# A change to a kernel

A Trainium2 kernel in raw Bass. Each change is traced through the code before it is run; then its result is given, and at the end why.

## The inputs

From the reference program:

~~~python
kernel_name = 'mk_decoder_preln_d2_seqx_r8_f68a12'
~~~

The reference program's inputs, by name, type and shape:

~~~text
x: float32 [32, 64, 256]
ctx_512: float32 [32, 64, 64]
L0_attn_W_Q: float32 [16, 256, 128]
L0_attn_W_K: float32 [16, 256, 128]
L0_attn_W_V: float32 [16, 256, 128]
L0_attn_W_O: float32 [16, 128, 256]
L0_attn_b_Q: float32 [16, 128]
L0_attn_b_K: float32 [16, 128]
L0_attn_b_V: float32 [16, 128]
L0_attn_b_O: float32 [256]
L0_ffn_ln1_w: float32 [256]
L0_ffn_ln2_w: float32 [256]
L0_ffn_Wq: float32 [256, 256]
L0_ffn_Wk: float32 [256, 256]
L0_ffn_Wv: float32 [256, 256]
L0_ffn_Wo: float32 [256, 256]
L0_ffn_A: float32 [256, 16]
L0_ffn_B: float32 [16, 1024]
L0_ffn_W_in_base: float32 [1024, 256]
L0_ffn_W_up_base: float32 [1024, 256]
L0_ffn_W_down: float32 [256, 1024]
L1_attn_W_mem: float32 [256, 288]
L1_attn_conv_k: float32 [4, 1, 288]
L1_attn_W_q: float32 [256, 512]
L1_attn_theta: float32 [1, 1, 32, 8, 8]
L1_attn_decay_slopes: float32 [28]
L1_attn_anchor_slopes: float32 [4]
L1_attn_score_scale: float32 [32]
L1_attn_W_re: float32 [32, 8, 48]
L1_attn_W_im: float32 [32, 8, 48]
L1_attn_norm_scale: float32 [1, 1, 32, 8]
L1_attn_W_out: float32 [768, 256]
L1_xattn_q_norm_w: float32 [256]
L1_xattn_k_norm_w: float32 [64]
L1_xattn_w_out: float32 [256, 256]
L1_ffn_gate_W_packed: int32 [2048, 128]
L1_ffn_gate_scales: float32 [2048, 8]
L1_ffn_up_W_packed: int32 [2048, 128]
L1_ffn_up_scales: float32 [2048, 8]
L1_ffn_down_W_packed: int32 [256, 1024]
L1_ffn_down_scales: float32 [256, 64]
~~~

## The kernel

This version passes the check below. Parts that the changes do not touch are left out, as marked.

~~~python
from contextlib import ExitStack
import numpy as np
import concourse.bass as bass
from concourse import mybir
STAGES = "123456"
ALU = mybir.AluOpType
ACT = mybir.ActivationFunctionType
F32 = mybir.dt.float32
F32R = mybir.dt.float32r
I32 = mybir.dt.int32
AX_X = mybir.AxisListType.X
P = 128
B, S, D = 32, 64, 256
TOK = B * S
NT = TOK // P
NC = D // P
EPS_LN = 1e-5
# ... lines 18 to 24 stand in the diff
    for name, n in sizes:
        out[name] = (at, n)
        at += n
    return out, at
def constants():
    cols, width = constant_columns()
    c = np.zeros((P, width), np.float32)
    def put(name, a):
        at, n = cols[name]
        c[:, at:at + n] = np.asarray(a, np.float32).reshape(P, n) if np.ndim(a) else a
    p = np.arange(P)
    put("ident", np.eye(P))
    put("tri", (p[:, None] <= p[None, :]) & (p[:, None] // S == p[None, :] // S))
    seen = np.arange(S)[None, :] <= (p % S)[:, None]
    put("mask_L0", np.where(seen, BIG, -1e5 * np.sqrt(128.0)))
# ... lines 40 to 45 stand in the diff
    put("rope_cos", np.concatenate([np.cos(ang), np.cos(ang)], 1))
    put("rope_sin", np.concatenate([-np.sin(ang), np.sin(ang)], 1))
    l = np.arange(512) % S
    put("age", np.where(p[:, None] < 28, -(S - 1 - l)[None, :], -l[None, :]))
    put("blk_k", p[:, None] // 8 == np.arange(16)[None, :])
    put("eps_ln", EPS_LN)
# ... lines 52 to 59 left out
def run_steps(eng, n, parts, unroll=2, head=None):
    last = max(lag for _, lag in parts)
    if head is None:
        head = unroll * (1 + -(-(last + 2) // unroll))
    turns = (n - head) // unroll
    if turns < 2:
        head, turns = n + last, 0
    def step(s):
        for part, lag in parts:
# ... lines 69 to 81 left out
def wait(eng, sem, value):
    if isinstance(value, int) and value <= 0:
        return
    eng.wait_ge(sem, value)
# ... lines 86 to 89 left out
        self.nc, self.ins, self.ctx = nc, ins, ctx
        self.cols, width = constant_columns()
# ... lines 92 to 95 left out
    def c(self, name, rows=P):
        at, n = self.cols[name]
        return self.const[0:rows, at:at + n]
class Room:
# ... lines 100 to 103 left out
    def sb(self, name, shape, dt=F32):
        return self.ctx.enter_context(self.nc.sbuf_tensor(f"{self.tag}_{name}", shape, dt))
    def ps(self, name, shape):
        return self.ctx.enter_context(self.nc.psum_tensor(f"{self.tag}_{name}", shape, F32))
    def sems(self, *names):
        made = [Room.kept.enter_context(self.nc.semaphore(f"{self.tag}_{n}")) for n in names]
        Room.used += made
        return made
def run_stage(core, stage):
    nc = core.nc
    with ExitStack() as ctx:
        Room.kept, Room.used = ctx, []
        stage(core)
        block = ctx.enter_context(nc.Block())
        numbers = sorted(s.num for s in Room.used)
        @block.sync
        def _(sp):
            first = 0
            for n in range(1, len(numbers) + 1):
# ... lines 123 to 129 stand in the diff
        stats, ready = core.stats, core.stats_ready
        core.stats_ready = False
        std = room.sb("std", [P, NT])
        half = room.sb("half", [P, NT])
        square = room.sb("square", [P, NT])
        root = room.sb("root", [P, NT])
        inv = room.sb("inv", [P, NT])
        stats_done, mv_done, std_done, rstd_done, square_done, root_done, inv_done = room.sems(
            "stats_done", "mv_done", "std_done", "rstd_done", "square_done", "root_done", "inv_done")
        block = ctx.enter_context(nc.Block())
        if prefetch:
# ... lines 141 to 146 stand in the diff
                for t in range(NT):
                    nc.vector.bn_stats(stats[:, t, :], core.x[:, t, :]).then_inc(stats_done, 1)
                dve.wait_ge(stats_done, NT)
            for t in range(NT):
                nc.vector.bn_aggr(mv[:, t, :], stats[:, t, :]).then_inc(mv_done, 1)
            dve.wait_ge(std_done, 1)
            nc.vector.reciprocal(rstd[:, :], std[:, :]).then_inc(rstd_done, 1)
# ... lines 154 to 157 left out
            nc.vector.tensor_tensor(half[:, :], mv[:, :, 1], rstd[:, :], ALU.mult).then_inc(square_done, 1)
            dve.wait_ge(square_done, 1)
            nc.vector.tensor_tensor(square[:, :], half[:, :], rstd[:, :], ALU.mult).then_inc(square_done, 1)
            dve.wait_ge(root_done, 1)
            nc.vector.reciprocal(inv[:, :], root[:, :]).then_inc(inv_done, 1)
            dve.wait_ge(inv_done, 1)
            nc.vector.tensor_tensor(factor[:, :], inv[:, :], rstd[:, :], ALU.mult).then_inc(inv_done, 1)
        @block.scalar
        def _(act):
            act.wait_ge(mv_done, NT)
            nc.scalar.activation(std[:, :], mv[:, :, 1], ACT.Sqrt, bias=core.c("eps_ln")).then_inc(std_done, 1)
            if rms_eps is not None:
                act.wait_ge(square_done, 2)
                nc.scalar.activation(root[:, :], square[:, :], ACT.Sqrt, bias=core.c(rms_eps)).then_inc(root_done, 1)
PARTS = ((0, 0), (0, 1), (1, 0))
def split_tokens(core, parts, mv, factor, tag, column_step=1, beside=None):
    nc = core.nc
    with ExitStack() as ctx:
        room = Room(nc, ctx, tag)
        xn = room.sb("xn", [P, 4, D])
        turned = room.ps("turned", [P, 4, 512])
        xn_done, turned_done, high_done, low_done = room.sems("xn_done", "turned_done", "high_done", "low_done")
        block = ctx.enter_context(nc.Block())
        def rows(t):
            return turned[:, t % 4, 0:D].rearrange("p (c q) -> p c q", c=NC)
        @block.vector
        def _(dve):
# ... lines 185 to 188 left out
            for t in range(NT):
                if t >= 4:
                    dve.wait_ge(turned_done, t - 3)
                nc.vector.tensor_scalar(xn[:, t % 4, :], core.x[:, t, :], mv[:, t, 0:1], factor[:, t:t + 1],
                                        ALU.subtract, ALU.mult).then_inc(xn_done, 1)
# ... lines 194 to 199 left out
            def _(pool):
                beside(pool)
        @block.scalar
        def _(act):
            for t in range(NT):
                act.wait_ge(turned_done, t + 1)
                nc.scalar.activation(parts[:, 0, :, t, :], rows(t), ACT.Copy).then_inc(high_done, 1)
        @block.tensor
        def _(pe):
            for t in range(NT):
                pe.wait_ge(xn_done, t + 1)
                wait(pe, low_done, t - 3)
                for c in range(NC):
                    cols = slice(c, D, 2) if column_step == 2 else slice(c * P, (c + 1) * P)
                    last = nc.tensor.transpose(turned[:, t % 4, c * P:(c + 1) * P], xn[:, t % 4, cols],
                                               core.c("ident"))
                last.then_inc(turned_done, 1)
def stage_L0_attention(core):
    nc, ins = core.nc, core.ins
    H, E = 16, 128
    G = 4
    TG = NT // G
    U = H * G
    SCALE = float(1.0 / np.sqrt(np.float32(E)))
    with ExitStack() as octx:
        oroom = Room(nc, octx, "s1")
        xnT = oroom.sb("xnT", [P, 2, NC, NT, P], F32R)
        mv = oroom.sb("mv", [P, NT, 2])
        rstd = oroom.sb("rstd", [P, NT])
# ... lines 229 to 234 left out
        (w_in0, w_in1, bias_in0, bias_in1, bo_in, o_full, w_low, wv_in, wv_low) = oroom.sems(
            "w_in0", "w_in1", "bias_in0", "bias_in1", "bo_in", "o_full", "w_low", "wv_in", "wv_low")
        w_in, bias_in = (w_in0, w_in1), (bias_in0, bias_in1)
        def load(sp, h, rnd, slot):
# ... lines 239 to 261 left out
        with ExitStack() as ctx:
# ... lines 263 to 266 left out
            sc = room.sb("sc", [P, TG, S])
            ex = room.sb("ex", [P, TG, S])
            mx = room.sb("mx", [P, TG])
            sm = room.sb("sm", [P, TG])
            rs = room.sb("rs", [P, TG])
            prob = room.sb("prob", [P, TG, P])
            probT = room.sb("probT", [P, TG * P])
# ... lines 274 to 277 left out
            s_ps = room.ps("s_ps", [P, 512])
            pT_ps = room.ps("pT_ps", [P, 512])
            z_ps = room.ps("z_ps", [P, 512])
            o_ps = room.ps("o_ps", [P, 2, 512])
# ... lines 282 to 289 left out
            def _(sp):
                run_steps(sp, H, [(lambda h, rnd, slot: None if isinstance(h, int) and h < 2 else load(sp, h, rnd, slot),
                                   0)], unroll=2)
            @block.tensor
            def _(pe):
                def weights(slot, part, m, c):
                    return w_parts[:, slot, part, m, c * E:(c + 1) * E]
                def values(u, g, half):
# ... lines 298 to 307 left out
                def project(u, rnd, k):
                    g, slot = k % G, k // G
# ... lines 310 to 326 left out
                def scores(u, rnd, k):
# ... lines 328 to 336 left out
                def turn(u, rnd, k):
                    pe.wait_ge(prob_done, u + 1)
                    wait(pe, pT_out, u)
                    for t in range(TG):
                        last = nc.tensor.transpose(pT_ps[:, t * P:(t + 1) * P], prob[:, t, :], core.c("ident"))
                    last.then_inc(pT_full, 1)
                def weigh(u, rnd, k):
                    pe.wait_ge(pT_out, u + 1)
                    pe.wait_ge(v_out, u + k % G + (2 if k < G else -2))
                    wait(pe, z_low, u)
                    for t in range(TG):
                        last = nc.tensor.matmul(z_ps[:, t * P:(t + 1) * P], v[:, k % G, t, k // G, :],
                                                probT[:, t * P:(t + 1) * P], start=True, stop=True)
                    last.then_inc(z_full, 1)
# ... lines 351 to 361 left out
            def _(act):
                def split_high(u, rnd, k):
                    if k % G != 1:
                        return
                    slot = k // G
# ... lines 367 to 377 left out
                def exponent(u, rnd, k):
                    act.wait_ge(shifted, u + 1)
                    nc.scalar.activation(ex[:, :, :], sc[:, :, :], ACT.Exp, scale=SCALE).then_inc(exped, 1)
                def probT_copy(u, rnd, k):
                    act.wait_ge(pT_full, u + 1)
                    nc.scalar.activation(probT[:, :], pT_ps[:, :], ACT.Copy).then_inc(pT_out, 1)
# ... lines 384 to 388 left out
                    def part(u, rnd, k):
                        if k >= G:
                            return
                        act.wait_ge(v_full, u + k + half + 1)
                        nc.scalar.activation(v[:, k, 2 * half:2 * half + 2, :, :],
                                             v_ps[:, :].rearrange("p (t h e) -> p t h e", t=2, h=2), ACT.Copy) \
                            .then_inc(v_out, 1)
# ... lines 396 to 404 left out
            def _(pool):
                def split_low(h, rnd, slot):
                    pool.wait_ge(w_high, h + 1)
                    nc.gpsimd.tensor_tensor(w_parts[:, slot, 1, :, :], w_raw[:, slot, :, :], w_parts[:, slot, 0, :, :],
                                            ALU.subtract).then_inc(w_low, 1)
                    if slot == 0:
                        pool.wait_ge(wv_high, rnd + 1)
                        nc.gpsimd.tensor_tensor(wv_parts[:, 1, :, :, :], wv_raw[:, :, :, :], wv_parts[:, 0, :, :, :],
                                                ALU.subtract).then_inc(wv_low, 1)
                run_steps(pool, H, [(split_low, 0)])
            @block.vector
            def _(dve):
                nc.vector.memset(prob[:, :, :], 0.0).then_inc(zeroed, 1)
                dve.wait_ge(zeroed, 1)
# ... lines 419 to 421 left out
                last.then_inc(zeroed, 1)
                dve.wait_ge(zeroed, 2)
                def z_low_part(u, rnd, k):
                    dve.wait_ge(z_high, u + 1)
                    nc.vector.scalar_tensor_tensor(out=zT[:, 1, :], in0=z_ps[:, :], scalar=bias[:, k // G, 2:3],
                                                   in1=zT[:, 0, :], op0=ALU.add, op1=ALU.subtract).then_inc(z_low, 1)
                def shift(u, rnd, k):
                    dve.wait_ge(s_full, u + 1)
# ... lines 430 to 433 left out
                    nc.vector.tensor_reduce(mx[:, :], sc[:, :, :], AX_X, ALU.max).then_inc(maxed, 1)
                    dve.wait_ge(maxed, u + 1)
                    nc.vector.tensor_tensor(sc[:, :, :], sc[:, :, :], mx[:, :].unsqueeze(2).to_broadcast([P, TG, S]),
                                            ALU.subtract).then_inc(shifted, 1)
                def add_out(u, rnd, k):
                    dve.wait_ge(o_full, u + 1)
# ... lines 440 to 447 left out
                def normalise(u, rnd, k):
                    dve.wait_ge(exped, u + 1)
                    nc.vector.tensor_reduce(sm[:, :], ex[:, :, :], AX_X, ALU.add).then_inc(summed, 1)
                    dve.wait_ge(summed, u + 1)
                    nc.vector.reciprocal(rs[:, :], sm[:, :]).then_inc(inverted, 1)
                    dve.wait_ge(inverted, u + 1)
                    for b in range(2):
                        rows = slice(b * S, (b + 1) * S)
                        last = nc.vector.tensor_tensor(prob[rows, :, b * S:(b + 1) * S], ex[rows, :, :],
                                                       rs[rows, :].unsqueeze(2).to_broadcast([S, TG, S]), ALU.mult)
                    last.then_inc(prob_done, 1)
                run_steps(dve, U, [(shift, 3), (normalise, 3), (z_low_part, 4), (add_out, 5)], unroll=8)
                core.stats_ready = True
# ... lines 461 to 640 stand in the diff
    H, E, R = 16, 16, 16
    PAIRS = H // 2
    KV = H if own else 4
    with ExitStack() as ctx:
        room = Room(nc, ctx, tag)
        zt = room.sb("zt", [P, 2, NC, P])
# ... lines 647 to 649 left out
        vrow = room.sb("vrow", [P, 2, 2, KV * E])
        qT = room.sb("qT", [P, 2, NC, P])
        kbd = room.sb("kbd", [P, 2, NC, 2, 2, S])
        vbd = room.sb("vbd", [P, 2, 2, PAIRS if own else KV, 2, E])
        sc = room.sb("sc", [P, H, S])
        ex = room.sb("ex", [P, 2, H, S])
        mx = room.sb("mx", [P, H])
        sm = room.sb("sm", [P, H])
        rs = room.sb("rs", [P, 2, H])
        probT = room.sb("probT", [P, 2, PAIRS // 2, P])
        att = room.sb("att", [P, 2, D])
        attT = room.sb("attT", [P, NC, P])
        th = room.sb("th", [R, P])
        s_ps = room.ps("s_ps", [P, 4, 512])
        pT_ps = room.ps("pT_ps", [P, 512])
# ... lines 665 to 667 left out
        o_ps, f_ps = of_ps[:, 0:D], of_ps[:, D:2 * D]
        def upto(n):
            return min(n, NT) if isinstance(n, int) else n
        (ready, y_done, y_added, v_in0, v_in1, qk_full, v_full, q_out, kbd_done, vbd_done, s_full, masked, maxed,
         shifted, exped, summed, inverted, pT_full, pT_out, o_full, att_done, aT_full, aT_out, f_full, tanhed,
         f_out, zeroed) = room.sems(
# ... lines 674 to 676 left out
        v_in = (v_in0, v_in1)
        block = ctx.enter_context(nc.Block())
        if not own:
            @block.sync
            def _(sp):
                def load(i, rnd, slot):
                    wait(sp, vbd_done, i - 1)
                    for half in range(2):
                        sp.dma_start(vrow[half * S:(half + 1) * S, slot, :, :],
                                     ins["ctx_512"].rearrange("b k d -> k b d")[:, bass.ds(i * 2, 2), :]) \
                            .then_inc(v_in[slot], 16)
                run_steps(sp, NT, [(load, 0)])
        @block.vector
        def _(dve):
            nc.vector.memset(vbd[:, :, :, :, :, :], 0.0).then_inc(zeroed, 1)
# ... lines 692 to 712 left out
            def spread_values(i, rnd, k):
# ... lines 714 to 717 left out
                for half in range(2):
                    rows = slice(half * S, (half + 1) * S)
# ... lines 720 to 726 left out
            def shift(i, rnd, k):
# ... lines 728 to 739 left out
            def denominators(i, rnd, k):
                dve.wait_ge(exped, i + 1)
                wait(dve, att_done, i - 1)
                nc.vector.tensor_reduce(sm[:, :], ex[:, k, :, :], AX_X, ALU.add).then_inc(summed, 1)
                dve.wait_ge(summed, i + 1)
                nc.vector.reciprocal(rs[:, k, :], sm[:, :]).then_inc(inverted, 1)
            def attended(i, rnd, k):
# ... lines 747 to 810 left out
        def _(act):
# ... lines 812 to 819 left out
            def exponent(i, rnd, k):
                act.wait_ge(shifted, i + 1)
                wait(act, pT_full, 2 * (i - 1))
                wait(act, summed, i - 1)
                nc.scalar.activation(ex[:, k, :, :], sc[:, :, :], ACT.Exp, scale=0.25).then_inc(exped, 1)
            def probT_copy(half):
                def part(i, rnd, k):
                    act.wait_ge(pT_full, 2 * i + half + 1)
                    nc.scalar.activation(probT[:, half, :, :], pT_ps[:, :].rearrange("p (b q) -> p b q", q=P),
                                         ACT.Copy).then_inc(pT_out, 1)
                return part
# ... lines 831 to 842 left out
        def _(pe):
# ... lines 844 to 867 left out
                    nc.tensor.transpose(qk_ps[:, c * P:(c + 1) * P], zt[:, k, c, :], core.c("ident"))
# ... lines 869 to 872 left out
            def scores(i, rnd, k):
# ... lines 874 to 943 left out
def feed_forward(core, tag, zT, gate_w, up_w, down_w, F, kind, mod=None, prepare=None, stats=False):
    nc = core.nc
    FC = F // P
    G = 4
    TG = NT // G
    U = G * FC
    with ExitStack() as ctx:
        room = Room(nc, ctx, tag)
# ... lines 952 to 956 left out
        o_ps = room.ps("o_ps", [P, TG, 512])
# ... lines 958 to 960 left out
        block = ctx.enter_context(nc.Block())
# ... lines 962 to 977 left out
            def part(u, rnd, f):
                if isinstance(u, int) and u < FC:
                    for j in ((0, 1, 2, 3) if u == 0 else (u + 3,)):
                        if j <= FC:
                            work(eng, j)
            return [(part, 0)]
        @block.sync
        def _(sp):
            if prepare:
                prepare.load(sp)
# ... lines 988 to 1057 left out
        def _(pool):
            def low(u, rnd, f):
                pool.wait_ge(high_done, u + 1)
                wait(pool, used, u - 1)
                nc.gpsimd.tensor_tensor(hid_parts[:, f % 2, 1, :], hid[:, f % 2, :], hid_parts[:, f % 2, 0, :],
                                        ALU.subtract).then_inc(low_done, 1)
            run_steps(pool, U, (step_of(prepare.gpsimd, pool) if prepare else []) + [(low, 0)], unroll=FC)
def stage_L0_ffn(core):
    nc, ins = core.nc, core.ins
    F, R = 1024, 16
    with ExitStack() as ctx:
        room = Room(nc, ctx, "s3")
        mv = room.sb("mv", [P, NT, 2])
        rstd = room.sb("rstd", [P, NT])
        factor = room.sb("factor", [P, NT])
# ... lines 1073 to 1086 left out
        high_done, low_done, zeroed = room.sems("high_done", "low_done", "zeroed")
# ... lines 1088 to 1105 left out
            def _(pe):
                pe.wait_ge(w_in, 16 * (len(loads) + 4))
                for ci in range(NC):
                    for co in range(NC):
                        last = nc.tensor.matmul(wa_ps[:, ci, 0:R], w["wo"][:, co, ci * P:(ci + 1) * P],
                                                w["A"][:, co, :], start=(co == 0), stop=(co == NC - 1))
                last.then_inc(wa_full, 1)
# ... lines 1113 to 1151 left out
        core.stats_ready = True
def stage_L1_attention(core):
    nc, ins = core.nc, core.ins
    K, KQ, M, H = 32, 4, 8, 8
# ... lines 1156 to 1158 left out
    GROUPS, TG = 4, NT // 4
# ... lines 1160 to 1167 left out
        oroom = Room(nc, octx, "s4")
        mv = oroom.sb("mv", [P, NT, 2])
        rstd = oroom.sb("rstd", [P, NT])
# ... lines 1171 to 1184 left out
            xT = room.sb("xT", [P, 2, NC, NT, P], F32R)
# ... lines 1186 to 1391 left out
            o_ps = room.ps("o_ps", [P, 512])
# ... lines 1393 to 1455 left out
                def add(u, i, half):
                    if half == 0:
                        return
                    dve.wait_ge(o_full, i + 1)
                    nc.vector.tensor_tensor(core.x[:, bass.ds(i, 1), :], core.x[:, bass.ds(i, 1), :],
                                            o_ps[:, D:2 * D].unsqueeze(1), ALU.add).then_inc(added, 1)
# ... lines 1462 to 1526 left out
                        last = nc.tensor.transpose(o_ps[:, n_ * P:(n_ + 1) * P], outs[:, half, n_, :], core.c("ident"))
# ... lines 1528 to 1558 left out
def stage_L1_cross(core):
    nc, ins = core.nc, core.ins
    KV, E = 4, 16
    W = KV * E
    with ExitStack() as ctx:
        room = Room(nc, ctx, "s5")
        mv = room.sb("mv", [P, NT, 2])
        rstd = room.sb("rstd", [P, NT])
        factor = room.sb("factor", [P, NT])
# ... lines 1568 to 1570 left out
        with ExitStack() as sctx:
# ... lines 1572 to 1580 left out
            def load_context(sp):
                sp.dma_start(raw[:, :, :], ins["ctx_512"].rearrange("(t b) k d -> (b k) t d", b=2)) \
                    .then_inc(loaded, 16)
                sp.dma_start(kw[:, :], ins["L1_xattn_k_norm_w"].rearrange("(a n) -> a n", a=1).to_broadcast([P, W])) \
                    .then_inc(loaded, 16)
                sp.dma_start(qw[:, :], ins["L1_xattn_q_norm_w"].rearrange("(a n) -> a n", a=1).to_broadcast([P, D])) \
                    .then_inc(loaded, 16)
                sp.dma_start(wo[:, :, :], ins["L1_woT"].rearrange("(c p) n -> p c n", p=P)).then_inc(loaded, 16)
# ... lines 1589 to 1591 left out
            def _(act):
                act.wait_ge(step_done, 2)
                nc.scalar.activation(root[:, :], ss[:, :], ACT.Sqrt, bias=core.c("eps_rms5"), scale=1.0 / W) \
                    .then_inc(rooted, 1)
# ... lines 1596 to 1619 left out
                nc.vector.tensor_tensor(kf, kf, core.c("rope_cos").unsqueeze(1).to_broadcast([P, NT * KV, E]),
                                        ALU.mult).then_inc(step_done, 1)
# ... lines 1622 to 1624 left out
class Dequantised:
    def __init__(self, nc, room, ins, F, minus_4, minus_12):
        self.nc, self.ins, self.pieces = nc, ins, 2 * F // D
# ... lines 1628 to 1630 left out
        self.scale = room.sb("scale", [P, 2, 3, D])
# ... lines 1632 to 1635 left out
        self.half = room.sb("half", [P, 2, 3, D])
# ... lines 1637 to 1651 left out
    def load(self, sp, steps=None):
        for k in steps or range(2, self.pieces // 2):
            wait(sp, self.scaled, 2 * (k - 1))
            sp.dma_start(self.packed[:, k % 2, :, :], self.ins["codes"][k]).then_inc(self.arrived[k % 2], 16)
            sp.dma_start(self.scale[:, k % 2, :, :], self.ins["scale_rows"][k]).then_inc(self.arrived[k % 2], 16)
    def vector(self, dve, j):
# ... lines 1658 to 1675 left out
        if j:
            j -= 1
            s = j % 2
            dve.wait_ge(self.summed, j + 1)
# ... lines 1680 to 1685 left out
    def scalar(self, act, j):
        nc = self.nc
        if j < self.pieces:
# ... lines 1689 to 1693 left out
            nc.scalar.activation(self.over6[:, s, :, :], self.code[:, s, :, :], ACT.Relu, bias=self.minus_12,
                                 scale=2.0).then_inc(self.overs, 1)
        if j:
            j -= 1
            act.wait_ge(self.full_done, j + 1)
            nc.scalar.activation(self.filled(0, j), self.over[:, j % 2, :, :], ACT.Copy).then_inc(self.high_done, 1)
    def gpsimd(self, pool, j):
        nc = self.nc
        if j < self.pieces:
            s = j % 2
            pool.wait_ge(self.overs, 2 * (j + 1))
            nc.gpsimd.tensor_tensor(self.over[:, s, :, :], self.over[:, s, :, :], self.over6[:, s, :, :], ALU.add) \
                .then_inc(self.summed, 1)
# ... lines 1707 to 1714 left out
def stage_L1_ffn(core):
    nc, ins = core.nc, core.ins
    F = 2048
    with ExitStack() as ctx:
        room = Room(nc, ctx, "s6")
        mv = room.sb("mv", [P, NT, 2])
        rstd = room.sb("rstd", [P, NT])
        zT = room.sb("zT", [P, 2, NC, NT, P], F32R)
        w = Dequantised(nc, Room(nc, ctx, "s6w"), ins, F, core.c("minus_4"), core.c("minus_12"))
        token_stats(core, mv, rstd, "s6n", prefetch=w.first_loads)
        split_tokens(core, zT, mv, rstd, "s6t", column_step=2)
        feed_forward(core, "s6f", zT, w.gate, w.up, w.down, F, ACT.Gelu_apprx_tanh, prepare=w)
def columns_by_parity(a):
    return a.reshape(a.shape[0], 8, P, 2).transpose(0, 1, 3, 2).reshape(a.shape[0], -1)
def by_steps(*matrices):
# ... lines 1730 to 1737 stand in the diff
    "WinT": lambda i: i["L0_ffn_W_in_base"].T,
    "WupT": lambda i: i["L0_ffn_W_up_base"].T,
    "WdownT": lambda i: i["L0_ffn_W_down"].T,
    "taps": lambda i: np.pad(i["L1_attn_conv_k"][:, 0, :].T, ((0, 96), (0, 0))),
    "slopes": lambda i: np.concatenate([i["L1_attn_decay_slopes"], i["L1_attn_anchor_slopes"]]),
    "norm_T": lambda i: i["L1_attn_norm_scale"].reshape(2, P).T,
# ... lines 1744 to 1746 left out
                                i["L1_ffn_down_W_packed"].T.reshape(8, P, D).transpose(1, 0, 2)),
    "scale_rows": lambda i: by_steps(np.repeat(columns_by_parity(i["L1_ffn_gate_scales"].T), 16, 0),
                                     np.repeat(columns_by_parity(i["L1_ffn_up_scales"].T), 16, 0),
                                     np.repeat(i["L1_ffn_down_scales"].T.reshape(8, 8, 1, D), 16, 2)
                                     .reshape(8, P, D).transpose(1, 0, 2)),
    "ln_ffn": lambda i: np.stack([i["L0_ffn_ln1_w"], i["L0_ffn_ln2_w"]]),
# ... lines 1753 to 1759 stand in the diff
def decoder(nc, ins, out):
    with ExitStack() as ctx:
        core = Core(nc, ctx, ins)
        run_stage(core, load)
        for n, stage in STAGE.items():
# ... lines 1765 to 1767 left out
def load(core):
    with ExitStack() as ctx:
        (x_in,) = Room(core.nc, ctx, "ld").sems("x_in")
        block = ctx.enter_context(core.nc.Block())
        @block.sync
        def _(sp):
            sp.dma_start(core.x[:, :, :], core.ins["x"].rearrange("(t p) d -> p t d", p=P)).then_inc(x_in, 16)
            sp.dma_start(core.const[:, :], core.ins["const"]).then_inc(x_in, 16)
            sp.wait_ge(x_in, 32)
def store(core, out):
    with ExitStack() as ctx:
        (stored,) = Room(core.nc, ctx, "st").sems("stored")
        block = ctx.enter_context(core.nc.Block())
        @block.sync
        def _(sp):
            sp.dma_start(out.rearrange("(t p) d -> p t d", p=P), core.x[:, :, :]).then_inc(stored, 16)
            sp.wait_ge(stored, 16)
# ... lines 1785 to 1799 left out
    ins, given = {}, {}
# ... lines 1801 to 1808 left out
~~~

## The check

Each version is built for the chip and then run in the instruction-level simulator with its race detector on. The run must end, and the outputs must be finite and agree with the reference within bounds. A version can fail by a data race, a semaphore race, a deadlock, NaN or inf, wrong values, a read of memory that it has not written, or a refusal by the build. The simulator fills memory that was never written with NaN and refuses most reads of bytes that still belong to an earlier tile. The race detector takes semaphore waits and drains, with what follows from them, as order. Queue order serves between TensorE's matmuls and transposes, except in the row-tile case below; on another engine it does not order a compute instruction's write after an earlier compute instruction's read, whatever the distance. It also counts as data races, when nothing orders them, two engines on one PSUM bank and 32-partition quadrant, reads included; two matmuls from different row tiles of one tiling mode into one bank and quadrant; and two Pool instructions in which different Q7 cores both read or both write the same 16 partitions, the cores being counted from each operand's start partition. A wait on an engine's compute instruction covers its earlier compute instructions. Most reads of SBUF or PSUM bytes last written under another tensor's name are refused, padding included.

## Change 1, to the kernel above

~~~diff
--- before.py
+++ after.py
@@ -18,7 +18,7 @@
 BIG = 3.0e38
 def constant_columns():
     sizes = [("ident", P), ("tri", P), ("mask_L0", S), ("mask_ffn", S), ("mask_L1", S),
-             ("blk8", 4), ("blk16", 2), ("rope_cos", 16), ("rope_sin", 16),
+             ("blk8", 4), ("half2", 2), ("blk16", 2), ("rope_cos", 16), ("rope_sin", 16),
              ("age", 512), ("blk_k", 16), ("eps_ln", 1), ("eps_rms", 1), ("eps_rms5", 1), ("half_pi", 1),
              ("round", 1), ("minus_4", 1), ("minus_12", 1), ("one", 1)]
     at, out = 0, {}
@@ -40,6 +40,7 @@
     put("mask_ffn", np.where(seen, BIG, -BIG))
     put("mask_L1", np.where(seen, BIG, -4e30))
     put("blk8", (p[:, None] % 32) // 8 == np.arange(4)[None, :])
+    put("half2", p[:, None] // S == np.arange(2)[None, :])
     put("blk16", (p[:, None] % 32) // 16 == np.arange(2)[None, :])
     inv = np.float32(1.0) / np.float32(10000.0) ** (np.arange(0, 16, 2, dtype=np.float32) / np.float32(16))
     ang = (p % S).astype(np.float32)[:, None] * inv[None, :]
@@ -123,7 +124,7 @@
                 if n == len(numbers) or numbers[n] != numbers[n - 1] + 1:
                     sp.sem_clear(range(numbers[first], numbers[n - 1] + 1))
                     first = n
-def token_stats(core, mv, rstd, tag, rms_eps=None, factor=None, prefetch=None):
+def token_stats(core, mv, rstd, tag, rms_eps=None, factor=None, prefetch=None, beside=None):
     nc = core.nc
     with ExitStack() as ctx:
         room = Room(nc, ctx, tag)
@@ -141,6 +142,10 @@
             @block.sync
             def _(sp):
                 prefetch(sp)
+        if beside:
+            @block.gpsimd
+            def _(pool):
+                beside(pool)
         @block.vector
         def _(dve):
             if not ready:
@@ -461,180 +466,192 @@
 def stage_L0_cross(core):
     nc, ins = core.nc, core.ins
     E, KV, GQ = 8, 8, 4
-    HEADS = KV * GQ
+    HEADS = 16
+    PAIRS = HEADS // 2
+    U = 2 * NT
+    CHUNK = 4
     SCALE = float(1.0 / np.sqrt(8.0))
     with ExitStack() as octx:
         oroom = Room(nc, octx, "s2")
         mv = oroom.sb("mv", [P, NT, 2])
         rstd = oroom.sb("rstd", [P, NT])
-        token_stats(core, mv, rstd, "s2n")
+        krep = oroom.sb("krep", [P, NT, 2, 2, S])
+        vrow = oroom.sb("vrow", [P, NT, 2, KV * E])
+        vbd = oroom.sb("vbd", [P, 2, 2, KV, 2, E + 1])
+        loads = oroom.sems("in0", "in1", "in2", "in3")
+        (zeroed,) = oroom.sems("zeroed")
+        def load_context(sp):
+            for n in range(NT // CHUNK):
+                tiles = slice(n * CHUNK, (n + 1) * CHUNK)
+                sp.dma_start(krep[:, tiles, :, :, :].rearrange("p t r b s -> p t (r b s)"),
+                             ins["ctx_rep4"][tiles, :, :].rearrange("t p n -> p t n")).then_inc(loads[n], 16)
+                for half in range(2):
+                    sp.dma_start(vrow[half * S:(half + 1) * S, tiles, :, :].rearrange("k t b d -> k (t b) d"),
+                                 ins["ctx_512"].rearrange("b k d -> k b d")[:, 2 * n * CHUNK:2 * (n + 1) * CHUNK, :]) \
+                        .then_inc(loads[n], 16)
+        def ones_column(pool):
+            nc.gpsimd.tensor_copy(vbd[:, :, :, :, :, E].rearrange("p k b v h -> p (k b v) h"),
+                                  core.c("half2").unsqueeze(1).to_broadcast([P, 4 * KV, 2])).then_inc(zeroed, 1)
+        token_stats(core, mv, rstd, "s2n", prefetch=load_context, beside=ones_column)
         with ExitStack() as ctx:
             room = Room(nc, ctx, "s2")
-            krep = room.sb("krep", [P, 2, 4, S])
-            vrow = room.sb("vrow", [P, 2, 2, KV * E])
-            kbd = room.sb("kbd", [P, 2, 4, GQ, S])
-            vbd = room.sb("vbd", [P, 2, KV, 2, 2, E])
-            xn = room.sb("xn", [P, 2, 4, 2, 2, GQ * E])
-            xT = room.sb("xT", [P, 2, 4, P])
+            xn = room.sb("xn", [P, 2, D])
+            xT = room.sb("xT", [P, 2, 2, P])
+            kbd = room.sb("kbd", [P, 2, 2, 2, GQ, S])
             sc = room.sb("sc", [P, HEADS, S])
             ex = room.sb("ex", [P, 2, HEADS, S])
             mx = room.sb("mx", [P, HEADS])
-            sm = room.sb("sm", [P, HEADS])
-            rs = room.sb("rs", [P, 2, HEADS])
-            probT = room.sb("probT", [P, 2, 8, P])
-            att = room.sb("att", [P, D])
+            rs = room.sb("rs", [P, HEADS])
+            probT = room.sb("probT", [P, 2, PAIRS, P])
+            att = room.sb("att", [P, 2, HEADS * E])
             s_ps = room.ps("s_ps", [P, 4, 512])
             pT_ps = room.ps("pT_ps", [P, 2, 512])
             x_ps = room.ps("x_ps", [P, 512])
             o_ps = room.ps("o_ps", [P, 512])
-            (k_in0, k_in1, v_in0, v_in1, xn_done, x_full, x_out, kbd_done, vbd_done, s_full, maxed, shifted, exped,
-             summed, inverted, pT_full, pT_out, o_full, att_done, att_mid, zeroed) = room.sems(
-                "k_in0", "k_in1", "v_in0", "v_in1", "xn_done", "x_full", "x_out", "kbd_done", "vbd_done", "s_full",
-                "maxed", "shifted", "exped", "summed", "inverted", "pT_full", "pT_out", "o_full", "att_done",
-                "att_mid", "zeroed")
-            k_in, v_in = (k_in0, k_in1), (v_in0, v_in1)
+            (xn_done, x_full, x_out, kbd_done, vbd_done, s_full, maxed, shifted, exped, pT_full, pT_out, o_full,
+             inverted, att_done, added) = room.sems(
+                "xn_done", "x_full", "x_out", "kbd_done", "vbd_done", "s_full", "maxed", "shifted", "exped",
+                "pT_full", "pT_out", "o_full", "inverted", "att_done", "added")
             block = ctx.enter_context(nc.Block())
-            @block.sync
-            def _(sp):
-                def load(i, rnd, slot):
-                    wait(sp, kbd_done, i - 1)
-                    sp.dma_start(krep[:, slot:slot + 1, :, :], ins["ctx_rep8"][bass.ds(i, 1), :, :, :]
-                                 .rearrange("t p m k -> p t m k")).then_inc(k_in[slot], 16)
-                    wait(sp, vbd_done, i - 1)
-                    for half in range(2):
-                        sp.dma_start(vrow[half * S:(half + 1) * S, slot, :, :],
-                                     ins["ctx_512"].rearrange("b k d -> k b d")[:, bass.ds(i * 2, 2), :]) \
-                            .then_inc(v_in[slot], 16)
-                run_steps(sp, NT, [(load, 0)])
+            def scores_of():
+                return s_ps[:, :, 0:GQ * S].rearrange("p m (g s) -> p m g s", s=S)
+            def attended_of():
+                return o_ps[:, 0:HEADS * (E + 1)].rearrange("p (h e) -> p h e", e=E + 1)
+            @block.gpsimd
+            def _(pool):
+                pool.wait_ge(zeroed, 1)
+                def operands(u, rnd, n):
+                    i, r, k = u // 2, u % 2, u // 2 % 2
+                    if r:
+                        return
+                    wait(pool, x_full, i - 1)
+                    nc.gpsimd.tensor_scalar(xn[:, k, :], core.x[:, i, :], mv[:, i, 0:1], rstd[:, i:i + 1],
+                                            ALU.subtract, ALU.mult).then_inc(xn_done, 1)
+                    pool.wait_ge(loads[i // CHUNK], 48)
+                    wait(pool, s_full, 2 * (i - 1))
+                    nc.gpsimd.tensor_tensor(
+                        kbd[:, k, :, :, :, :].rearrange("p r b g s -> p (r b) g s"),
+                        krep[:, i, :, :, :].rearrange("p r b s -> p (r b) s").unsqueeze(2)
+                        .to_broadcast([P, 4, GQ, S]),
+                        core.c("blk8").unsqueeze(1).unsqueeze(3).to_broadcast([P, 4, GQ, S]),
+                        ALU.mult).then_inc(kbd_done, 1)
+                    wait(pool, o_full, 2 * (i - 1))
+                    nc.gpsimd.tensor_tensor(
+                        vbd[:, k, :, :, :, 0:E].rearrange("p b v h d -> p (b v) h d"),
+                        vrow[:, i, :, :].rearrange("p b (v d) -> p (b v) d", d=E).unsqueeze(2)
+                        .to_broadcast([P, 2 * KV, 2, E]),
+                        core.c("half2").unsqueeze(1).unsqueeze(3).to_broadcast([P, 2 * KV, 2, E]),
+                        ALU.mult).then_inc(vbd_done, 1)
+                def add(u, rnd, n):
+                    i, r = u // 2, u % 2
+                    cols = slice(r * P, (r + 1) * P)
+                    pool.wait_ge(att_done, u + 1)
+                    nc.gpsimd.tensor_tensor(core.x[:, i, cols], core.x[:, i, cols], att[:, u % 2, :], ALU.add) \
+                        .then_inc(added, 1)
+                run_steps(pool, U, [(operands, 0), (add, 6)], unroll=2, head=U + 6)
             @block.vector
             def _(dve):
-                nc.vector.memset(vbd[:, :, :, :, :, :], 0.0).then_inc(zeroed, 1)
-                nc.vector.memset(xn[:, :, :, :, :, :], 0.0).then_inc(zeroed, 1)
-                dve.wait_ge(zeroed, 2)
-                def normalise(i, rnd, k):
-                    wait(dve, x_full, i - 1)
-                    for b in range(2):
-                        rows = slice(b * S, (b + 1) * S)
-                        last = nc.vector.tensor_scalar(
-                            xn[rows, k, :, :, b, :].rearrange("p m r n -> p r m n"),
-                            core.x[rows, bass.ds(i, 1), :].rearrange("p t (r m n) -> p (t r) m n", r=2, m=4),
-                            mv[rows, bass.ds(i, 1), 0:1], rstd[rows, bass.ds(i, 1)], ALU.subtract, ALU.mult)
-                    last.then_inc(xn_done, 1)
-                def spread_values(i, rnd, k):
-                    dve.wait_ge(v_in[k], (rnd + 1) * 32)
-                    for half in range(2):
-                        rows = slice(half * S, (half + 1) * S)
-                        last = nc.vector.tensor_copy(
-                            vbd[rows, k, :, :, half, :].rearrange("p v b d -> p b v d"),
-                            vrow[rows, k, :, :].rearrange("p b (v d) -> p b v d", d=E))
-                    last.then_inc(vbd_done, 1)
-                def shift(i, rnd, k):
-                    dve.wait_ge(s_full, i + 1)
-                    s = s_ps[:, :, :].rearrange("p j (h s) -> p (j h) s", s=S)
-                    nc.vector.tensor_reduce(mx[:, :], s, AX_X, ALU.max).then_inc(maxed, 1)
-                    dve.wait_ge(maxed, i + 1)
-                    wait(dve, exped, i)
-                    nc.vector.tensor_tensor(sc[:, :, :], s, mx[:, :].unsqueeze(2).to_broadcast([P, HEADS, S]),
-                                            ALU.subtract).then_inc(shifted, 1)
-                def denominators(i, rnd, k):
-                    dve.wait_ge(exped, i + 1)
-                    nc.vector.tensor_reduce(sm[:, :], ex[:, k, :, :], AX_X, ALU.add).then_inc(summed, 1)
-                    dve.wait_ge(summed, i + 1)
-                    nc.vector.reciprocal(rs[:, k, :], sm[:, :]).then_inc(inverted, 1)
-                def add(i, rnd, k):
-                    dve.wait_ge(o_full, i + 1)
-                    dve.wait_ge(inverted, i + 1)
-                    wait(dve, att_done, i)
-                    for b in range(2):
-                        rows = slice(b * S, (b + 1) * S)
-                        last = nc.vector.tensor_tensor(
-                            att[rows, :].rearrange("p (n h d) -> p n h d", h=2, d=E),
-                            o_ps[rows, :].rearrange("p (n b h d) -> p n b h d", b=2, h=2, d=E)[:, :, b, :, :],
-                            rs[rows, k, :].rearrange("p (n h) -> p n h", h=2).unsqueeze(3)
-                            .to_broadcast([S, HEADS // 2, 2, E]), ALU.mult)
-                    last.then_inc(att_mid, 1)
-                    dve.wait_ge(att_mid, i + 1)
-                    nc.vector.tensor_tensor(core.x[:, bass.ds(i, 1), :], core.x[:, bass.ds(i, 1), :],
-                                            att[:, :].unsqueeze(1), ALU.add).then_inc(att_done, 1)
-                run_steps(dve, NT, [(normalise, 0), (add, 4), (denominators, 2), (spread_values, 2), (shift, 1)])
-            @block.gpsimd
-            def _(pool):
-                def spread(i, rnd, k):
-                    pool.wait_ge(k_in[k], (rnd + 1) * 16)
-                    wait(pool, s_full, i - 1)
-                    for m in range(4):
-                        last = nc.gpsimd.tensor_tensor(
-                            kbd[:, k, m, :, :], krep[:, k, m, :].unsqueeze(1).to_broadcast([P, GQ, S]),
-                            core.c("blk8").unsqueeze(2).to_broadcast([P, GQ, S]), ALU.mult)
-                    last.then_inc(kbd_done, 1)
-                run_steps(pool, NT, [(spread, 0)])
+                def shift(u, rnd, n):
+                    dve.wait_ge(s_full, u + 1)
+                    nc.vector.tensor_reduce(mx[:, :].rearrange("p (m g) -> p m g", m=4), scores_of(), AX_X, ALU.max) \
+                        .then_inc(maxed, 1)
+                    dve.wait_ge(maxed, u + 1)
+                    wait(dve, exped, u)
+                    nc.vector.tensor_tensor(
+                        sc[:, :, :].rearrange("p (m g) s -> p m g s", m=4), scores_of(),
+                        mx[:, :].rearrange("p (m g) -> p m g", m=4).unsqueeze(3).to_broadcast([P, 4, GQ, S]),
+                        ALU.subtract).then_inc(shifted, 1)
+                def attended(u, rnd, n):
+                    dve.wait_ge(o_full, u + 1)
+                    nc.vector.reciprocal(rs[:, :].unsqueeze(2), attended_of()[:, :, E:E + 1]).then_inc(inverted, 1)
+                    dve.wait_ge(inverted, u + 1)
+                    wait(dve, added, u - 1)
+                    nc.vector.tensor_tensor(att[:, u % 2, :].rearrange("p (h e) -> p h e", e=E),
+                                            attended_of()[:, :, 0:E],
+                                            rs[:, :].unsqueeze(2).to_broadcast([P, HEADS, E]), ALU.mult) \
+                        .then_inc(att_done, 1)
+                run_steps(dve, U, [(shift, 3), (attended, 5)], unroll=2, head=U + 5)
             @block.scalar
             def _(act):
-                def xT_copy(i, rnd, k):
+                def exponent(u, rnd, n):
+                    act.wait_ge(shifted, u + 1)
+                    wait(act, pT_full, 2 * (u - 1))
+                    nc.scalar.activation(ex[:, u % 2, :, :], sc[:, :, :], ACT.Exp, scale=SCALE).then_inc(exped, 1)
+                def probT_copy(half):
+                    def part(u, rnd, n):
+                        act.wait_ge(pT_full, 2 * u + half + 1)
+                        wait(act, o_full, u - 1)
+                        nc.scalar.activation(probT[:, u % 2, 4 * half:4 * half + 4, :],
+                                             pT_ps[:, half, :].rearrange("p (n q) -> p n q", q=P), ACT.Copy) \
+                            .then_inc(pT_out, 1)
+                    return part
+                def xT_copy(u, rnd, n):
+                    i, r, k = u // 2, u % 2, u // 2 % 2
+                    if r:
+                        return
                     act.wait_ge(x_full, i + 1)
-                    wait(act, s_full, i - 1)
-                    nc.scalar.activation(xT[:, k, :, :], x_ps[:, :].rearrange("p (m q) -> p m q", m=4), ACT.Copy) \
+                    wait(act, s_full, 2 * (i - 1))
+                    nc.scalar.activation(xT[:, k, :, :], x_ps[:, 0:D].rearrange("p (r q) -> p r q", r=2), ACT.Copy) \
                         .then_inc(x_out, 1)
-                def exponent(i, rnd, k):
-                    act.wait_ge(shifted, i + 1)
-                    wait(act, pT_full, 2 * (i - 1))
-                    wait(act, inverted, i - 1)
-                    nc.scalar.activation(ex[:, k, :, :], sc[:, :, :], ACT.Exp, scale=SCALE).then_inc(exped, 1)
-                def probT_copy(half):
-                    def part(i, rnd, k):
-                        act.wait_ge(pT_full, 2 * i + half + 1)
-                        wait(act, o_full, i) if half else None
-                        nc.scalar.activation(probT[:, half, :, :], pT_ps[:, :, :].rearrange("p a (b q) -> p (a b) q", q=P),
-                                             ACT.Copy).then_inc(pT_out, 1)
-                    return part
-                run_steps(act, NT, [(xT_copy, 1), (probT_copy(0), 3), (probT_copy(1), 3), (exponent, 1)])
+                run_steps(act, U, [(exponent, 4), (probT_copy(1), 5), (xT_copy, 2), (probT_copy(0), 4)], unroll=2,
+                          head=U + 5)
             @block.tensor
             def _(pe):
-                def turn_x(i, rnd, k):
+                pe.wait_ge(zeroed, 1)
+                def turn_x(u, rnd, n):
+                    i, r, k = u // 2, u % 2, u // 2 % 2
+                    if r:
+                        return
                     pe.wait_ge(xn_done, i + 1)
                     wait(pe, x_out, i)
-                    for m in range(4):
-                        last = nc.tensor.transpose(x_ps[:, m * P:(m + 1) * P], xn[:, k, m, :, :, :].rearrange("p r b n -> p (r b n)"),
+                    for c in range(2):
+                        last = nc.tensor.transpose(x_ps[:, c * P:(c + 1) * P], xn[:, k, c * P:(c + 1) * P],
                                                    core.c("ident"))
                     last.then_inc(x_full, 1)
-                def scores(i, rnd, k):
+                def scores(u, rnd, n):
+                    i, r, k = u // 2, u % 2, u // 2 % 2
                     pe.wait_ge(x_out, i + 1)
                     pe.wait_ge(kbd_done, i + 1)
-                    wait(pe, shifted, i)
-                    for kv in range(KV):
-                        r, m = kv // 4, kv % 4
-                        rows = slice(r * S, (r + 1) * S)
-                        last = nc.tensor.matmul(
-                            s_ps[:, kv // 2, kv % 2 * GQ * S:(kv % 2 + 1) * GQ * S], xT[rows, k, m, :],
-                            kbd[rows, k, m, :, :].rearrange("p g s -> p (g s)"), start=True, stop=True)
+                    wait(pe, shifted, u)
+                    for b in range(2):
+                        for m in range(4):
+                            rows = slice(32 * m, 32 * m + 32)
+                            last = nc.tensor.matmul(s_ps[b * S:(b + 1) * S, m, 0:GQ * S],
+                                                    xT[rows, k, r, b * S:(b + 1) * S],
+                                                    kbd[rows, k, r, b, :, :].rearrange("p g s -> p (g s)"),
+                                                    start=True, stop=True)
                     last.then_inc(s_full, 1)
                 def turn(half):
-                    def part(i, rnd, k):
-                        pe.wait_ge(exped, i + 1)
-                        wait(pe, pT_out, 2 * i + half)
-                        for n in range(8):
-                            pair = half * 8 + n
-                            last = nc.tensor.transpose(
-                                pT_ps[:, n // 4, (n % 4) * P:(n % 4 + 1) * P],
-                                ex[:, k, 2 * pair:2 * pair + 2, :].rearrange("p h s -> p (h s)"), core.c("ident"))
+                    def part(u, rnd, n):
+                        pe.wait_ge(exped, u + 1)
+                        wait(pe, pT_out, 2 * u - 1 + half)
+                        for m in range(4):
+                            pair = half * 4 + m
+                            last = nc.tensor.transpose(pT_ps[:, half, m * P:(m + 1) * P],
+                                                       ex[:, u % 2, 2 * pair:2 * pair + 2, :]
+                                                       .rearrange("p h s -> p (h s)"), core.c("ident"))
                         last.then_inc(pT_full, 1)
                     return part
                 def weigh(half):
-                    def part(i, rnd, k):
-                        pe.wait_ge(pT_out, 2 * i + half + 1)
+                    def part(u, rnd, n):
+                        i, r, k = u // 2, u % 2, u // 2 % 2
+                        pe.wait_ge(pT_out, 2 * u + half + 1)
                         if half == 0:
-                            wait(pe, att_mid, i)
+                            wait(pe, att_done, u)
                             pe.wait_ge(vbd_done, i + 1)
-                        for n in range(8):
-                            pair = half * 8 + n
-                            last = nc.tensor.matmul(
-                                o_ps[:, pair * 4 * E:(pair + 1) * 4 * E], probT[:, half, n, :],
-                                vbd[:, k, pair // 2, :, :, :].rearrange("p b h d -> p (b h d)"), start=True, stop=True)
+                        for m in range(4):
+                            pair = half * 4 + m
+                            for b in range(2):
+                                last = nc.tensor.matmul(
+                                    o_ps[b * S:(b + 1) * S, pair * 2 * (E + 1):(pair + 1) * 2 * (E + 1)],
+                                    probT[:, u % 2, pair, b * S:(b + 1) * S],
+                                    vbd[:, k, b, 4 * r + pair // 2, :, :].rearrange("p h d -> p (h d)"),
+                                    start=True, stop=True)
                         if half:
                             last.then_inc(o_full, 1)
                     return part
-                run_steps(pe, NT, [(turn_x, 1), (turn(0), 3), (scores, 1), (turn(1), 3), (weigh(0), 3),
-                                   (weigh(1), 3)])
+                run_steps(pe, U, [(scores, 3), (weigh(0), 5), (turn(0), 4), (weigh(1), 5), (turn(1), 4),
+                                  (turn_x, 2)], unroll=2, head=U + 5)
 def attention16(core, mode, tag, mv, rstd, factor, w, zT=None, mT=None, beside=None):
     nc, ins = core.nc, core.ins
     own = mode == "ffn"
@@ -1730,8 +1747,8 @@
     return np.stack([m.reshape(P, 8, D).transpose(1, 0, 2) for m in matrices], 2)
 LAYOUTS = {
     "bias_L0": lambda i: np.stack([i["L0_attn_b_Q"], i["L0_attn_b_K"], i["L0_attn_b_V"]], 2),
-    "ctx_rep8": lambda i: np.repeat(i["ctx_512"].reshape(NT, 2, S, 2, 4, 1, 8), 4, 5)
-        .transpose(0, 3, 1, 5, 6, 4, 2).reshape(NT, P, 4, S),
+    "ctx_rep4": lambda i: np.repeat(i["ctx_512"].reshape(NT, 2, S, 2, 4, 1, 8), 4, 5)
+        .transpose(0, 4, 5, 6, 3, 1, 2).reshape(NT, P, 4 * S),
     "WqT": lambda i: i["L0_ffn_Wq"].T,
     "WkT": lambda i: i["L0_ffn_Wk"].T,
     "WvT": lambda i: i["L0_ffn_Wv"].T,
@@ -1753,7 +1770,7 @@
 }
 USED = {"x", "const", "bias_L0", "L0_attn_b_O", "L0_attn_W_Q", "L0_attn_W_K", "L0_attn_W_V",
         "L0_attn_W_O",
-        "ctx_512", "ctx_rep8", "WqT", "WkT", "WvT", "WinT", "WupT", "WdownT", "L0_ffn_Wo", "L0_ffn_A",
+        "ctx_512", "ctx_rep4", "WqT", "WkT", "WvT", "WinT", "WupT", "WdownT", "L0_ffn_Wo", "L0_ffn_A",
         "L0_ffn_B", "ln_ffn", "L1_attn_W_mem", "L1_attn_W_q", "taps", "slopes", "norm_T",
         "L1_attn_score_scale", "L1_attn_theta", "L1_attn_W_re", "L1_attn_W_im", "L1_attn_W_out", "L1_woT",
         "L1_xattn_k_norm_w", "L1_xattn_q_norm_w", "codes", "scale_rows"}
~~~

### Trace

1. The hunks, in order.
- `constant_columns`/`constants`: adds `half2`, 2 columns, 1 where `p // 64` equals the column.
- `token_stats`: adds `beside`, a Pool program inside its block.
- `stage_L0_cross`: works on half tiles, `U = 32`, 16 heads each. `krep`, `vrow`, `vbd` move to the outer room. All context is loaded during the statistics by `load_context` on four semaphores `loads`. `vbd` gains a ones column (E+1 = 9), so the softmax denominators come out of `o_ps`.
- Pool now runs `operands` (xn, kbd, vbd) and `add`; DVE runs `shift` and `attended`; ACT and PE have new lists and lags. Banks: `s_ps` 4, `pT_ps` 2, `x_ps` 1, `o_ps` 1.
- `LAYOUTS`/`USED`: `ctx_rep8` becomes `ctx_rep4`, `[NT, P, 256]`.

2. Loads. Each `loads[n]` receives one krep DMA and two vrow DMAs, 3 × 16 = 48, and Pool waits `loads[i // CHUNK], 48`. Only the full count is used, which is what the Trainium skill's DMA page requires. For n = 3 the tiles are 12 to 15 and the vrow source slice is 24:32, 8 batches against 4 × 2 rows. This closes.

3. First writer of `vbd`. `ones_column` writes index E for both slots: 2·2·8 = 32 groups by 2, matching `to_broadcast([P, 4 * KV, 2])`. `vbd_done` covers 0:E. PE waits `zeroed` 1 and `vbd_done` i+1 before reading all nine. No byte is unwritten.

4. Scores. For m, rows 32m:32m+32 of `xT` and `kbd` go to bank m of `s_ps`. Do different row tiles meet in one bank? Row tile m writes only bank m, and b selects output partitions 0:64 or 64:128, so no. In `weigh`, K is 128 rows and the two b write separate quadrants. Each matmul has `start=True` and accumulates nothing, so cleared bits cost nothing. The largest column of `o_ps` is 8 × 18 = 144, inside a bank.

5. `run_steps` with `head=U + 6`: `(32 - 38) // 2` is below 2, so `head, turns = n + last, 0`, all unrolled with integer u. The visible loop `for part, lag in parts:` walks the list in order in each step s, so Pool at step s does `operands(s)` and then `add(s - 6)`. The body of `step` is left out; the lag meaning follows from `n + last` steps.

6. ACT and PE by hand. ACT step s: exponent(s-4), probT1(s-5), xT_copy(s-2), probT0(s-4). So `pT_out` is 2u+1 after probT0(u) and 2u+2 after probT1(u).
- turn(0) waits 2u-1, that is probT0(u-1); turn(1) waits 2u, probT1(u-1). Both are exact.
- weigh waits 2u+1 and 2u+2, also exact.
- PE step s puts turn_x(s-2) last; ACT's xT_copy(s-2) stands after exponent(s-4) and probT1(s-5), the two that PE step s needs. No cycle arises between these two.

7. Buffers reused.
- `ex` slot u%2: `wait(act, pT_full, 2 * (u - 1))` covers the turns of u-2.
- `probT`: `wait(act, o_full, u - 1)` covers weigh(u-2).
- `sc`: `wait(dve, exped, u)`. `s_ps`: `wait(pe, shifted, u)`. `o_ps`: `wait(pe, att_done, u)`.
- `mx`, rewritten by the reduce of u+1, is safe because `s_full` u+2 follows `shifted` u+1. `rs` is safe in the same way through `att_done`.
- `xn`, `kbd`, `vbd` in slot i%2: x_full i-1, s_full 2(i-1), o_full 2(i-1), each the last use by tile i-2.
- `att` in slot u%2: `wait(dve, added, u - 1)` covers add(u-2).
No race shows; every wait names exactly the previous user of the slot.

8. Are those exact waits satisfiable in Pool's order? The Pool waits on later engines, and DVE waits on Pool's `added`. First trips:
- Step 0, i = 0: o_full value -2, skipped. Step 2, i = 1: value 0, skipped.
- Step 4, i = 2: o_full ≥ 2, so weigh(1), which needs att_done ≥ 1, attended(0), whose wait on `added` is -1 and skipped. This passes.
- Step 6, i = 3: `wait(pool, o_full, 2 * (i - 1))` asks o_full ≥ 4, so weigh(1) half of u = 3 must finish.

9. Following step 6. The half-0 part of weigh at u = 3 executes `wait(pe, att_done, u)`, att_done ≥ 3, so attended(2) must finish. attended(2) executes `wait(dve, added, u - 1)`, added ≥ 1, so add(0) must have run. add(0) has lag 6: it belongs to Pool step 6, and in `[(operands, 0), (add, 6)]` it stands after `operands(6)`. Steps 0 to 5 hold no add, since s - 6 is negative. So Pool waits for o_full 4 before issuing the very add that o_full 4 needs.

10. Can any other instruction raise these counts? `added` is incremented only in `add`, `att_done` only in `attended`, `o_full` only in weigh(1). The o_full wait is on the Pool's own program, ahead of add(0) in order, and a blocked wait holds all that follows it. Does o_full possibly reach 4 without u = 3? It increments once per u, so count 4 means u = 0 to 3. Does PE's att_done guard perhaps come after the o_full increment? It is in half 0, ahead of weigh(1) of the same u in PE's step. The circle Pool → PE → DVE → Pool closes on every schedule.

11. The general trip agrees: operands(2i) needs adds through 2i-6, while only those through 2i-7 were issued by step 2i-1. It is short by one for each i ≥ 3. Timing cannot change it.

12. Remaining places. `ctx_rep4` transposes to (t, m, rep, e, r, b, s): partitions 4·4·8 = 128 with m·32 leading, columns r, b, s, matching `krep[:, i, r, b, s]` and `xn` columns r·128 + m·32 + g·8 + e. `blk8` picks g inside each 32. The head order m·4+g matches pair // 2 as the kv head. Pool touches only SBUF; all its operands start at partition 0. Nothing here would fail before the stall.

13. Weighing: no race, unwritten read or illegal operand was found ahead of tile 3. The circular wait at Pool step 6 is certain. The forecast is that the run stops with Pool waiting on `o_full`, PE on `att_done` and DVE on `added`.

Verdict before the run: it deadlocks (chance of passing: 4 in 100).

### Result

The version deadlocked.

~~~text
DeadlockException: Deadlock detected!
simulate(): machine quiescent with 11 timeline(s) still parked — deadlock:
  Core 0: DVE waits for PL, PL waits for PE, PE waits for DVE.
  The program has branches, so an instruction said to be still to come may never run.
  Core 0: DVE is stuck at I-3255 (TensorTensor, kernel.py:569): s2_added (Sem170) is 0 and must be >= 1. PL I-3070 (TensorTensor, kernel.py:549) would add 1, but comes 1 instruction after I-3068, where PL is stuck; 31 more instructions would add to it.
  Core 0: PL is stuck at I-3068 (TensorTensor, kernel.py:539): s2_o_full (Sem167) is 3 and must be >= 4. PE I-4075 (Matmult, kernel.py:645) would add 1, but comes 21 instructions after I-4052, where PE is stuck; 28 more instructions would add to it.
  Core 0: PE is stuck at I-4052 (EventSemaphore, just before kernel.py:645): s2_att_done (Sem169) is 2 and must be >= 3. DVE I-3255 (TensorTensor, kernel.py:569) would add 1, but DVE is stuck at it; 29 more instructions would add to it.
  Core 0: ACT
~~~

## Trying a fix

Steps 9 and 10 found this: PL I-3068 at `s2_o_full` 3 of 4, PE I-4052 at `s2_att_done` 2 of 3, DVE I-3255 at `s2_added` 0 of 1. The repair must issue `add(0)` ahead of `operands(6)`; reordering Pool's list does, keeping every wait. The ACT line is cut.

~~~diff
--- before.py
+++ after.py
@@ -549,5 +549,5 @@
                     nc.gpsimd.tensor_tensor(core.x[:, i, cols], core.x[:, i, cols], att[:, u % 2, :], ALU.add) \
                         .then_inc(added, 1)
-                run_steps(pool, U, [(operands, 0), (add, 6)], unroll=2, head=U + 6)
+                run_steps(pool, U, [(add, 6), (operands, 0)], unroll=2, head=U + 6)
             @block.vector
             def _(dve):
~~~

At Pool step 2i, `add(2i-6)` now precedes the wait for `o_full` 2i-2, giving exactly the count `attended(2i-4)` needs. The moved `add(u)` asks only `att_done` u+1; weigh(u) stands behind scores(u+2), whose operands were issued by Pool step u+2, so no new circle is found. Slots and banks are unchanged. The remaining risk is a fault in tiles the run never reached, or in the output values; it looks small. Chance of passing: 90 in 100.

The patched version passed the check.

The pass confirms that the swap removes the circle and that no second fault stood behind it in the simulator; the patched version was not run on a chip. It is a cure, with every guard kept. The try's words that the repair must issue `add(0)` ahead of `operands(6)` are too strict: with the guards as they are, `add(0)` need only precede `wait(pool, o_full, 2 * (i - 1))` inside it. The swap also puts the `xn` and `kbd` writes of a tile behind the `add` of the same Pool step, which the circle did not require. Lag 5 for `add` in the old order was not run.

## Why change 1 failed

A blocked wait holds the later instructions of its engine's program, so an increment from that same program that it needs, even by way of other engines, has to be issued ahead of it. The Trainium skill's page "PSUM — Partial Sum Buffer" agrees that GpSimdE queues are strict FIFO. Before the change Pool ran only `spread` in this stage's main block, with no wait on `o_full`, and DVE itself added to `core.x`, so no other engine waited for an add by Pool.

The trace in hindsight. The forecast was right, and step 9 decided it. Recounted, step 11 holds: for i = 3 the wait needs the add of index 2i-6 = 0, while none has been issued by the end of Pool step 5. Step 5 of the trace took the part order from the visible loop but had to infer the meaning of a lag, as the body of `step` is left out; the message bears it out by placing the first add just after the stalled wait. Steps 4, 7 and 12 named no second fault, and the patched version passed with all the lines they examined unchanged.

To carry over. When a change gives an engine both an early buffer refill and a late consumer step, follow each refill wait round the other engines and check that every increment it needs on the engine's own program is issued earlier, by lag and by order in the list.
